# A change to a kernel

A Trainium2 kernel in raw Bass. Each change is traced through the code before it is run; then its result is given, and at the end why.

## The inputs

From the reference program:

~~~python
kernel_name = 'mk_early_fusion_d1_tok_img256_r4_9b449a'
~~~

The reference program's inputs, by name, type and shape:

~~~text
x: float32 [128, 64, 64, 1]
txt: float32 [128, 32, 64]
L0_tok_p_w: float32 [3, 32]
L0_tok_p_b: float32 [32]
L0_tok_fw1: float32 [4, 32, 32, 12, 12, 2]
L0_tok_fw2: float32 [4, 32, 32, 12, 12, 2]
L0_tok_w_w: float32 [4, 32, 32]
L0_tok_w_b: float32 [4, 32]
L0_tok_bn_g: float32 [4, 32]
L0_tok_bn_b: float32 [4, 32]
L0_tok_q_w: float32 [32, 1]
L0_tok_q_b: float32 [1]
L0_attn_E: float32 [64, 256]
L0_attn_Dx: float32 [256, 64]
L0_attn_Dy: float32 [256, 64]
L0_ffn_Wr: float32 [64, 8]
L0_ffn_W1s: float32 [64, 256]
L0_ffn_b1s: float32 [256]
L0_ffn_W2s: float32 [256, 64]
L0_ffn_b2s: float32 [64]
L0_ffn_W1p: float32 [8, 64, 256]
L0_ffn_b1p: float32 [8, 256]
L0_ffn_W2p: float32 [8, 256, 64]
L0_ffn_b2p: float32 [8, 64]
~~~

## The kernel

This version passes the check below. Parts that the changes do not touch are left out, as marked.

~~~python
from contextlib import ExitStack
import numpy as np
import concourse.bass as bass
from concourse import mybir
F32 = mybir.dt.float32
ALU = mybir.AluOpType
ACT = mybir.ActivationFunctionType
AX = mybir.AxisListType
P = 128
S = 64
C = 32
G = P // C
PX = S * S
M1 = M2 = 12
KX = 2 * M1
MODES = M1 * M2
HALF = MODES // 2
CH = 512
NCH = PX // CH
NB = 18
EPS = 1e-5
DECAY = 0.97
Y2, YZ, PAIR, DCZ = 0, 2 * NB + 1, 4 * NB + 2, 4 * NB + 13
ACC = DCZ + 2
def shape_constants():
# ... lines 26 to 30 left out
    row = np.zeros((S, 32))
# ... lines 32 to 47 left out
    for g in range(G):
        for s in range(2):
            for a2 in range(2):
                for r in range(4):
                    for b in range(4):
                        p, x = 32 * g + 16 * a2 + 4 * r + b, 16 * r + 4 * (2 * s + a2) + b
                        c, sn = np.cos(ang * x * kx), np.sin(ang * x * kx)
                        for k in range(2):
                            cols, part = slice(16 * k, 16 * k + M1), slice(M1 * k, M1 * k + M1)
# ... lines 57 to 81 left out
    centred = lin.astype(f) - lin.astype(f).mean()
# ... lines 83 to 103 left out
def at_least(eng, sem, value):
    if isinstance(value, int) and value <= 0:
        return
    eng.wait_ge(sem, value)
def walk(eng, n, body, head=2):
# ... lines 109 to 123 left out
class Semaphores:
    def __init__(self, ctx, nc):
        def sem(name):
            return ctx.enter_context(nc.semaphore(name))
        self.in_a = sem("in_a")
        self.in_b = sem("in_b")
        self.par_in = sem("par_in")
        self.const_in = sem("const_in")
        self.u_in0 = sem("u_in0")
# ... lines 133 to 135 left out
        self.y_in0 = sem("y_in0")
        self.y_in1 = sem("y_in1")
        self.bn_done = sem("bn_done")
        self.tr_done = sem("tr_done")
        self.vt_ready = sem("vt_ready")
        self.fy_done = sem("fy_done")
# ... lines 142 to 144 left out
        self.fx_done = sem("fx_done")
        self.sp_ready = sem("sp_ready")
        self.sp_out0 = sem("sp_out0")
        self.sp_out1 = sem("sp_out1")
        self.w_in = sem("w_in")
# ... lines 150 to 154 left out
        self.y_out0 = sem("y_out0")
        self.y_out1 = sem("y_out1")
        self.ix_done = sem("ix_done")
        self.s_ready = sem("s_ready")
# ... lines 159 to 167 left out
        self.step = sem("step")
        self.aggr = sem("aggr")
        self.pe_step = sem("pe_step")
        self.act_step = sem("act_step")
# ... lines 172 to 210 left out
        self.pj_in = sem("pj_in")
        self.lx_done = sem("lx_done")
        self.lx_ready = sem("lx_ready")
# ... lines 214 to 219 stand in the diff
    nc.gpsimd.sem_clear(sems.range)
    nc.all_engine_barrier()
class Chain:
    def __init__(self, eng, sem, base=0):
        self.eng, self.sem, self.base, self.n = eng, sem, base, 0
    def then(self, ins):
        self.n += 1
        ins.then_inc(self.sem, 1)
        self.eng.wait_ge(self.sem, self.base + self.n)
# ... lines 229 to 260 left out
    rows, turned = slice(64 * k, 64 * k + C), slice(64 * k + C, 64 * k + 2 * C)
# ... lines 262 to 279 left out
def image_phase(nc, sems, K, images, isp, fw, par, d):
    s = sems
    B = K["images"]
    with ExitStack() as ctx:
        def sb(name, shape):
            return ctx.enter_context(nc.sbuf_tensor("im_" + name, shape, F32))
        px, vt, at, sx = sb("u", [P, PX]), sb("vt", [P, G, 1024]), sb("at", [P, 2, C, 32]), sb("sx", [P, 6, B])
        raw, ct, signed = sb("raw", [P, C * MODES]), sb("ct", [P, 2, HALF]), sb("signed", [P, 2, C])
        lift, rows_x, mid, dc = sb("lift", [4, P]), sb("rows", [P, 4]), sb("mid", [P, 2]), sb("dc", [1, B])
        ps = ctx.enter_context(nc.psum_tensor("im_ps", [P, 2, 4, CH], F32))
        gram, wflat, view = K["gram"], K["mixw"][:, :, :].rearrange("p m r -> p (m r)"), spectra(K)
        block = ctx.enter_context(nc.Block())
# ... lines 292 to 336 left out
        def _(pool):
            pool.wait_ge(s.in_b, 16)
            nc.gpsimd.tensor_copy(view[:, :, 1], ct[:, 1].rearrange("p (x e o) -> p e x o", e=6, o=1).broadcast_to([P, 6, M1, B]))\
                .then_inc(s.xm_a, 1)
# ... lines 341 to 443 left out
    B = K["images"]
# ... lines 445 to 456 left out
        rows = slice(C * g, C * g + C)
# ... lines 458 to 461 left out
        rows = slice(C * g, C * g + C)
# ... lines 463 to 488 left out
    ve = nc.vector
    B = K["images"]
# ... lines 491 to 563 left out
def norm_vector(nc, dve, s, K, B, first, scale_bias, w, t, st, ones, ps, between=None):
    ve = nc.vector
# ... lines 566 to 575 left out
        c.then(ve.scalar_tensor_tensor(out=gram[:, 0:1], in0=gram[:, 3:4], scalar=-1.0 / PX, in1=gram[:, 0:1],
                                       op0=ALU.mult, op1=ALU.add))
# ... lines 578 to 603 left out
    c.then(ve.scalar_tensor_tensor(out=t[:, 13:14], in0=t[:, 3:4], scalar=1.0 / PX, in1=K["w_b"][:, 0:1],
                                   op0=ALU.mult, op1=ALU.add))
# ... lines 606 to 641 left out
        block = vt[:, k // 32, C * (k % 32):C * (k % 32) + C]
        ins = nc.tensor.matmul(ps[C * (k % 4):C * (k % 4) + C, :], block, block, start=(k < 4), stop=(k >= P - 4))
    return ins
def modes_window(K, i):
    B = K["images"]
# ... lines 647 to 650 left out
def layer_phase(nc, sems, tag, K, V, n, images, par, fw, layer, scale_bias):
# ... lines 652 to 654 left out
    with ExitStack() as ctx:
        v = ctx.enter_context(nc.sbuf_tensor(f"p_v{tag}", [P, 3, PX], F32))
        vt = ctx.enter_context(nc.sbuf_tensor(f"p_vt{tag}", [P, G, 1024], F32))
        at = ctx.enter_context(nc.sbuf_tensor(f"p_at{tag}", [P, 2, C, 32], F32))
        sp = ctx.enter_context(nc.sbuf_tensor(f"p_sp{tag}", [P, G, 6, 32], F32))
        st = ctx.enter_context(nc.sbuf_tensor(f"p_t{tag}", [P, 2, 16, C, 2], F32))
        yt = ctx.enter_context(nc.sbuf_tensor(f"p_yt{tag}", [P, 6, G, C], F32))
        ps = ctx.enter_context(nc.psum_tensor(f"p_ps{tag}", [P, 2, 4, CH], F32))
# ... lines 663 to 666 left out
        w_in = [s.mixw_in, s.w_tmp, s.mix_low, s.mix_high]
        u_in, u_out = [s.u_in0, s.u_in1], [s.u_out0, s.u_out1, s.u_out2, s.u_in2]
        loads, before = (2, 4) if first else (1, 0)
# ... lines 670 to 680 left out
        block = ctx.enter_context(nc.Block())
# ... lines 682 to 723 left out
        def _(pool):
            for i in range(n - 1):
                pool.wait_ge(s.sp_ready, i + 2)
                for j in range(2):
                    for k in range(2):
                        nc.gpsimd.tensor_copy(view[64 * k:64 * k + 64, :, j, :, G * i:G * i + G],
                                              sp[64 * j:64 * j + 64, :, :, 16 * k:16 * k + M1].rearrange("p g k x -> p k x g"))\
                            .then_inc(s.sx_done, 1)
                pool.wait_ge(s.sx_done, 4 * i + 4)
                if 1 <= i < 1 + PIECES:
                    pool.wait_ge(w_in[(i - 1) % 4], 16 * ((i - 1) // 4 + 1))
                    for piece in range(2 * (i - 1), 2 * (i - 1) + 2):
                        turn_weights(pool, s.w_fix, K, piece)
                    pool.wait_ge(s.w_fix, 4 * i)
# ... lines 738 to 897 left out
def last_phase(nc, sems, K, L, V, n, par, layer, scale_bias, d, h_img, project, spread):
    s = sems
    B = G * n
    NV = 9
    scale, bias = scale_bias
    with ExitStack() as ctx:
        def sb(name, shape):
            return ctx.enter_context(nc.sbuf_tensor("l_" + name, shape, F32))
# ... lines 906 to 908 left out
        ps = ctx.enter_context(nc.psum_tensor("l_ps", [P, 8, CH], F32))
# ... lines 910 to 915 left out
        sy, hb = xf[:, 4 * PX:4 * PX + 16 * B], v[5]
# ... lines 917 to 923 left out
        block = ctx.enter_context(nc.Block())
        @block.gpsimd
        def _(pool):
            nc.gpsimd.memset(L["ones"][:, :], 1.0).then_inc(s.yo_zero, 1)
        @block.sync
        def _(eng):
# ... lines 930 to 950 left out
            hv = h_img.rearrange("n g (r a m) -> (n g) a r m", r=4, a=4)
# ... lines 952 to 1029 left out
            nc.tensor.matmul(ps[:, 7, 1:2], L["ones"][:, :], qs[0:C, 1:2], start=True, stop=True).then_inc(s.wq_done, 1)
# ... lines 1031 to 1082 left out
def operator(nc, ctx, sems, d, h_img):
    B = d["x"].shape[0]
    n = B // G
    layers = d["w_w"].shape[0]
    def sb(name, shape, c=ctx):
        return c.enter_context(nc.sbuf_tensor("k_" + name, shape, F32))
# ... lines 1089 to 1105 left out
    par = {"w_w": d["w_w"], "w_b": d["w_b"], "bn_g": d["bn_g"], "bn_b": d["bn_b"]}
# ... lines 1107 to 1109 left out
    for name, shape in (("lift_px", [P, P]), ("lift_st", [P, 4])):
# ... lines 1111 to 1124 left out
def token_constants(T, D):
    t = np.arange(T)
    gap = t[None, :] - 1 - t[:, None]
    decay = np.where(gap >= 0, np.float64(DECAY) ** np.maximum(gap, 0), 0.0)
    return {"decay": decay.astype(np.float32)}
def norm_statistics(nc, chain, st, w, eps):
    ve = nc.vector
    me, se, mo, so = (st[:, :, j] for j in (1, 2, 4, 5))
    chain.then(ve.tensor_tensor(w[:, 0], me, mo, ALU.add))
    chain.then(ve.tensor_tensor(w[:, 1], me, mo, ALU.subtract))
    chain.then(ve.tensor_tensor(w[:, 2], se, so, ALU.add))
    chain.then(ve.tensor_scalar(w[:, 0], w[:, 0], 0.5, None, ALU.mult))
    chain.then(ve.scalar_tensor_tensor(out=w[:, 1], in0=w[:, 1], scalar=0.25, in1=w[:, 1], op0=ALU.mult, op1=ALU.mult))
    chain.then(ve.scalar_tensor_tensor(out=w[:, 2], in0=w[:, 2], scalar=1.0 / S, in1=eps, op0=ALU.mult, op1=ALU.add))
# ... lines 1139 to 1236 stand in the diff
    for half in range(2):
        rows = slice(D * half, D * half + D)
        eng.dma_start(X["w1"][rows, 0, :], d["W1s"]).then_inc(done, 16)
        eng.dma_start(X["w1"][rows, 1:, :], d["W1p"].rearrange("e d f -> d e f")).then_inc(done, 16)
        eng.dma_start(X["units"][rows, :], d["eye"][0:D, 0:D]).then_inc(done, 16)
    eng.dma_start(X["w2"][:, 0], d["W2s"].rearrange("(t p) d -> p t d", p=P)).then_inc(done, 16)
    for e in range(E):
        eng.dma_start(X["w2"][:, 1 + e], d["W2p"][e].rearrange("(t p) d -> p t d", p=P)).then_inc(done, 16)
    with nc.allow_non_contiguous_dma("biases to partitions"):
# ... lines 1246 to 1274 stand in the diff
                pe.wait_ge(s.vt_ready, i + 1)
                at_least(pe, s.u_in0, 2 * i)
# ... lines 1277 to 1285 stand in the diff
                pe.wait_ge(s.u_in0, 2 * i + 2)
                pe.wait_ge(s.u_in1, 2 * i + 2)
# ... lines 1288 to 1299 stand in the diff
                if i >= 1:
# ... lines 1301 to 1363 stand in the diff
            for sweep in range(5):
                c.then(ve.scalar_tensor_tensor(out=sm[:, 1:T], in0=sg[:, 0:T - 1], scalar=DECAY, in1=us[:, 1:T],
                                               op0=ALU.mult, op1=ALU.add))
                c.then(ve.tensor_scalar(sg[:, :], sm[:, :], 1e12, 1.0, ALU.mult, ALU.min))
# ... lines 1368 to 1377 stand in the diff
        body(k, k % 2, k // 2)
    if n > HEAD + 2:
        with eng.Fori(HEAD // 2, n // 2 - 1) as m:
            body(2 * m, 0, m)
# ... lines 1382 to 1388 stand in the diff
    n, HT, CT = B // NB, 4 * T, NB * T
    READ, VALUE, ROW = (slice(NB * j, NB * j + NB) for j in range(3))
    NORM = 10
    with ExitStack() as ctx:
        def sb(name, shape):
            return ctx.enter_context(nc.sbuf_tensor("at_" + name, shape, F32))
        cf = sb("cf", [P, 2, 2, CT])
        x = sb("x", [P, 2, 2, CT])
        hb = sb("h", [T, 2, NB, D])
        sc = sb("sc", [T, CT])
        lat = sb("lat", [P, 2, HT])
        y = sb("y", [P, 2, CT])
        vr = sb("vr", [T, NB, D])
        e2 = sb("e2", [T, NB, D])
        e2t = sb("e2t", [P, 2, HT])
        le = sb("le", [T, 2, NB, D])
# ... lines 1405 to 1410 stand in the diff
        ps_t = ctx.enter_context(nc.psum_tensor("at_pt", [P, CH], F32))
        ps_y = [ctx.enter_context(nc.psum_tensor(f"at_py{b}", [P, CH], F32)) for b in range(2)]
        ps_v = ctx.enter_context(nc.psum_tensor("at_pv", [T, CH], F32))
        logits = [t[0:T, HT:HT + 4 * 8] for t in (ps_t, ps_l)]
        cf_in, h_in, le_in, e_out = [s.u_in0, s.u_in1], [s.y_in0, s.y_in1], [s.sp_out0, s.sp_out1], [s.u_out0, s.u_out1]
        block = ctx.enter_context(nc.Block())
        def valid(step):
            return not isinstance(step, int) or 0 <= step < n
        def every_second(t, h):
# ... lines 1420 to 1427 stand in the diff
                    for q in range(2):
# ... lines 1429 to 1443 stand in the diff
            gp = nc.gpsimd
            def scale(j, par, r):
                pool.wait_ge(cf_in[par], 32 * r + 32)
# ... lines 1447 to 1460 stand in the diff
        @block.scalar
        def _(act):
            def normed(out, src, par, cols, sem):
# ... lines 1464 to 1467 left out
            def body(k, par, r):
                act.wait_ge(s.aggr, k + 1)
                nc.scalar.activation(w[:, par, 4], w[:, par, 3], ACT.Sqrt).then_inc(s.act_step, 1)
                if valid(k + 1):
                    act.wait_ge(s.t2_done, k + 2)
                    nc.scalar.copy(lat[:, 1 - par, :], ps_l[:, 0:HT]).then_inc(s.a2_ready, 1)
                j = k - 1
                if valid(j):
                    act.wait_ge(s.wq_ready, k + 1)
                    normed(vr, vr, par, VALUE, s.hq_done)
                j = k - 3
                if valid(j):
                    act.wait_ge(s.tt_done, j + 1)
                    at_least(act, e_out[1 - par], 32 * (r - 2 + par))
                    nc.scalar.copy(e2t[:, 1 - par, :], ps_t[:, 0:HT]).then_inc(s.t_ready, 1)
                if valid(k):
                    act.wait_ge(s.ix_done, k + 1)
                    at_least(act, s.hq_ready, k)
                    nc.scalar.copy(vr[:, :, :].rearrange("t b d -> t (b d)"), ps_v[:, :]).then_inc(s.yo_ready, 1)
                if valid(j):
                    act.wait_ge(s.t_ready, j + 1)
                    for h in range(2):
                        act.dma_start(e2t_dram[:, bass.ds(CT * j + HT * h, HT)], e2t[D * h:D * h + D, 1 - par, :]).then_inc(e_out[1 - par], 16)
                j = k - 2
                if valid(j):
                    act.wait_ge(s.wq_ready, k + 1)
                    normed(e2, hb[:, par], par, ROW, s.pw_done)
                j = k - 3
                if valid(j):
                    act.wait_ge(s.um_done, j + 1)
                    for h in range(2):
                        nc.scalar.copy(W["gate"][:, bass.ds(NB * j + 4 * h, 4), :], logits[h].rearrange("p (b e) -> p b e", b=4))\
                            .then_inc(s.sp_ready, 1)
                j = k - 1
                if valid(j):
                    act.wait_ge(s.hq_ready, j + 1)
                    nc.scalar.copy(W["h2"][:, bass.ds(NB * j, NB), :], hb[:, 1 - par]).then_inc(s.uo_ready, 1)
            act.wait_ge(s.t2_done, 1)
            nc.scalar.copy(lat[:, 0, :], ps_l[:, 0:HT]).then_inc(s.a2_ready, 1)
# ... lines 1507 to 1510 left out
        def _(dve):
            ve = nc.vector
            def stats(src, cols, sem):
                for b in range(NB):
                    ve.bn_stats(st[:, cols.start + b, :], src[:, b, :]).then_inc(sem, 1)
            def scan(j, par):
                for q in range(2):
                    dve.wait_ge(s.a_ready, 2 * j + q + 1)
                    at_least(dve, s.fy_done, 2 * (j - 1))
# ... lines 1520 to 1531 stand in the diff
                for h in range(2):
                    dve.wait_ge(s.mix_done, 4 * k + 2 * q + h + 1)
                    ve.scalar_tensor_tensor(out=every_second(y[:, q, :], h), in0=(ps_y, ps_s)[q][h][:, 0:HT].rearrange("p (i t) -> p i t", t=T),
                                            scalar=0.0, in1=every_second(x[:, par, q, :], h), op0=ALU.max, op1=ALU.mult).then_inc(s.mix_low, 1)
            def body(k, par, r):
                if valid(k):
                    dve.wait_ge(s.fx_done, k + 1)
                    stats(ps_a[:, :].rearrange("t (b d) -> t b d", b=NB), READ, s.vt_ready)
                if valid(k - 2):
                    dve.wait_ge(s.hq_ready, k - 1)
                    stats(hb[:, par], ROW, s.st_done)
                if valid(k - 1):
# ... lines 1544 to 1554 stand in the diff
                    dve.wait_ge(s.vt_ready, NB * (k + 1))
                at_least(dve, s.st_done, min(NB * (2 * k - 1), 2 * NB * n) if isinstance(k, int) else NB * (2 * k - 1))
                c = Chain(dve, s.step, NORM * k)
                norm_statistics(nc, c, st, w[:, par], eps[:, :])
                dve.sem_inc(s.aggr, 1)
                c.then(ve.tensor_scalar(eps[:, VALUE], w[:, par, 3, READ], EPS, None, ALU.mult))
                dve.wait_ge(s.act_step, k + 1)
                c.then(ve.reciprocal(w[:, par, 5], w[:, par, 4]))
                c.then(ve.scalar_tensor_tensor(out=w[:, par, 1], in0=w[:, par, 0], scalar=-1.0, in1=w[:, par, 5], op0=ALU.mult, op1=ALU.mult))
                dve.sem_inc(s.wq_ready, 1)
# ... lines 1565 to 1569 left out
            ve.memset(st[:, :, :], 0.0).then_inc(s.w_fix, 1)
            ve.memset(w[:, :, :, :], 1.0).then_inc(s.w_fix, 1)
            ve.memset(eps[:, :], EPS).then_inc(s.w_fix, 1)
            dve.wait_ge(s.w_fix, 3)
# ... lines 1574 to 1580 stand in the diff
            def scores(j, par):
                pe.wait_ge(s.bn_done, 2 * j + 2)
                at_least(pe, s.mix_low, 4 * (j - 1))
                at_least(pe, s.s_ready, 2 * j)
                pe.nop(nofuse=True)
                for q in range(2):
# ... lines 1587 to 1591 left out
                    ins.then_inc(s.fy_done, 1)
            def reads(j, par, r, between):
                pe.wait_ge(le_in[par], 16 * r + 16)
# ... lines 1595 to 1597 left out
                for q in range(2):
                    pe.wait_ge(s.s_ready, 2 * j + q + 1)
# ... lines 1600 to 1614 left out
                    nc.tensor.matmul((ps_y, ps_s)[q][h][:, 0:HT], W["DyT"][rows, P * q:P * q + P], lat[rows, par, :], start=True, stop=True)\
# ... lines 1616 to 1642 left out
                            ins = nc.tensor.matmul(ps_t[D * h:D * h + D, T * i:T * i + T], e2[:, 4 * h + i, :], W["eye"][0:T, 0:T],
                                                   start=True, stop=True)
# ... lines 1645 to 1651 left out
                            ins = nc.tensor.matmul(ps_v[:, D * b:D * b + D], y[:, q, T * b:T * b + T], W["ET"][:, q, :],
                                                   start=(q == 0), stop=(q == 1))
# ... lines 1654 to 1662 left out
                            ins = nc.tensor.matmul(logits[h][:, 8 * i:8 * i + 8], e2t[rows, 1 - par, T * i:T * i + T], W["Wr"][rows, :],
                                                   start=True, stop=True)
# ... lines 1665 to 1668 left out
def gate_phase(nc, sems, W, d, gates):
    s = sems
    T, B, D = W["e"].shape
    E = 8
    with ExitStack() as ctx:
        def sb(name, shape):
            return ctx.enter_context(nc.sbuf_tensor("g_" + name, shape, F32))
# ... lines 1676 to 1682 left out
        pt = [ctx.enter_context(nc.psum_tensor(f"g_pt{b}", [P, CH], F32)) for b in range(2)]
        pb = [ctx.enter_context(nc.psum_tensor(f"g_pb{b}", [T, CH], F32)) for b in range(4)]
        gate = W["gate"]
        block = ctx.enter_context(nc.Block())
# ... lines 1687 to 1695 left out
        def _(eng):
            eng.dma_start(b2s[:, :], d["b2s"].rearrange("(o d) -> o d", o=1).broadcast_to([T, D])).then_inc(s.in_a, 16)
            eng.wait_ge(s.w_fix, 1)
            for b in range(16):
                eng.dma_start(b2[E * b:E * b + E, b, :], d["b2p"]).then_inc(s.w_in, 16)
            store_gates(eng, 0, s.y_out0)
        @block.gpsimd
        def _(pool):
            nc.gpsimd.memset(b2[:, :, :], 0.0).then_inc(s.w_fix, 1)
        @block.scalar
        def _(act):
            act.wait_ge(s.aggr, 1)
            nc.scalar.activation(p[:, :, :], q[:, :, :], ACT.Exp).then_inc(s.act_step, 1)
            store_gates(act, 1, s.y_out1)
        @block.tensor
        def _(pe):
            pe.wait_ge(s.w_in, 256)
            pe.wait_ge(s.aggr, 2)
            for t in range(B // 16):
                at_least(pe, s.vt_ready, t - 1)
                nc.tensor.transpose(pt[t % 2][:, 0:T], gate[:, 16 * t:16 * t + 16, :].rearrange("p b e -> p (b e)"),
                                    W["eye"][0:T, 0:T]).then_inc(s.tr_done, 1)
                pe.wait_ge(s.vt_ready, t + 1)
                at_least(pe, s.st_done, 2 * t - 2)
                for hh in range(2):
                    ins = nc.tensor.matmul(pb[2 * (t % 2) + hh][:, :], mt[:, t, :],
                                           b2[:, 8 * hh:8 * hh + 8, :].rearrange("p b d -> p (b d)"), start=True, stop=True)
                ins.then_inc(s.fx_done, 1)
        @block.vector
        def _(dve):
# ... lines 1726 to 1754 left out
            h2 = W["h2"]
# ... lines 1756 to 1766 left out
def expert_phase(nc, sems, W, X, out, e2t_dram, gates):
    s = sems
    T, B, D = W["e"].shape
    E, NB = 8, 4
    n, CT = B // NB, NB * T
    TILES = 2 * (E + 1)
    with ExitStack() as ctx:
        def sb(name, shape, dt=F32):
            return ctx.enter_context(nc.sbuf_tensor("x_" + name, shape, dt))
        w1, w2, b1, units = X["w1"], X["w2"], X["b1"], X["units"]
        et = sb("et", [P, 2, CT])
# ... lines 1778 to 1784 left out
        block = ctx.enter_context(nc.Block())
# ... lines 1786 to 1807 left out
        def _(act):
            def body(i, par, r, last):
                for j in range(TILES):
                    t = TILES * i + j
                    act.wait_ge(s.fy_done, t + 1)
                    if j % 2 == 0 and not (isinstance(i, int) and i == 0 and j < 6):
                        act.wait_ge(s.fx_done, (E + 1) * i + j // 2 - 2)
                    nc.scalar.activation(ht[:, j % 6, :], ps_h[(2 * par + j) % 4][:, 0:CT], ACT.Gelu,
                                         bias=b1[:, j // 2, j % 2:j % 2 + 1]).then_inc(s.a_ready, 1)
            walk(act, n, body)
# ... lines 1818 to 1849 left out
        def _(pe):
# ... lines 1851 to 1864 left out
            def outputs(i, par, e):
# ... lines 1866 to 1877 left out
                ins.then_inc(s.fx_done, 1)
            def turn(i, par):
                pe.wait_ge(s.s_ready, i + 1)
# ... lines 1881 to 1899 left out
def tokens(nc, ctx, sems, d, h_img, out):
    B, L, D = d["txt"].shape
    T = S + L
    def sb(name, shape, c=ctx):
# ... lines 1904 to 1935 stand in the diff
    expert_phase(nc, sems, W, X, out, e2t_dram, gates)
    end_phase(nc, sems)
def program(nc, d, out):
    B = d["x"].shape[0]
    h_img = nc.dram_tensor("image_rows", (B // G, G, PX), F32).ap()
    with ExitStack() as ctx:
        sems = Semaphores(ctx, nc)
        with ExitStack() as c:
            operator(nc, c, sems, d, h_img)
        tokens(nc, ctx, sems, d, h_img, out)
# ... lines 1946 to 1948 left out
def kernel(**inputs):
# ... lines 1950 to 1954 left out
    B, L, D = inputs["txt"].shape
# ... lines 1956 to 1965 left out
~~~

## The check

Each version is built for the chip and then run in the instruction-level simulator with its race detector on. The run must end, and the outputs must be finite and agree with the reference within bounds. A version can fail by a data race, a semaphore race, a deadlock, NaN or inf, wrong values, a read of memory that it has not written, or a refusal by the build. The simulator fills memory that was never written with NaN and refuses most reads of bytes that still belong to an earlier tile. The race detector takes semaphore waits and drains, with what follows from them, as order. Queue order serves between TensorE's matmuls and transposes, except in the row-tile case below; on another engine it does not order a compute instruction's write after an earlier compute instruction's read, whatever the distance. It also counts as data races, when nothing orders them, two engines on one PSUM bank and 32-partition quadrant, reads included; two matmuls from different row tiles of one tiling mode into one bank and quadrant; and two Pool instructions in which different Q7 cores both read or both write the same 16 partitions, the cores being counted from each operand's start partition. A wait on an engine's compute instruction covers its earlier compute instructions. Most reads of SBUF or PSUM bytes last written under another tensor's name are refused, padding included.

## Change 1, to the kernel above

~~~diff
--- before.py
+++ after.py
@@ -214,6 +214,19 @@
         self.lx_out = sem("lx_out")
         self.lx_in = sem("lx_in")
         self.wq_ready = sem("wq_ready")
+        self.eye_in = sem("eye_in")
+        self.dx_in = sem("dx_in")
+        self.dy_in = sem("dy_in")
+        self.dx_ready = sem("dx_ready")
+        self.dy_ready = sem("dy_ready")
+        self.dx_turned = sem("dx_turned")
+        self.dy_turned = sem("dy_turned")
+        self.dxt_ready = sem("dxt_ready")
+        self.scale_ready = sem("scale_ready")
+        self.scale_turned = sem("scale_turned")
+        self.sums_in = sem("sums_in")
+        self.coef_ready = sem("coef_ready")
+        self.dk_ready = sem("dk_ready")
         self.px_done = sem("px_done")
         self.range = range(self.in_a.num, self.px_done.num + 1)
 def end_phase(nc, sems):
@@ -1139,98 +1152,6 @@
     chain.then(ve.tensor_tensor(w[:, 3], w[:, 1], w[:, 2], ALU.add))
 def spread_over(ap, D):
     return ap.rearrange("p (n o) -> p n o", o=1).broadcast_to([ap.shape[0], ap.shape[1], D])
-def token_norm_phase(nc, sems, W, h_img, txt, d, le_dram):
-    s = sems
-    h = W["e"]
-    T, B, D = h.shape
-    halves = (slice(0, B // 2), slice(B // 2, B))
-    with ExitStack() as ctx:
-        le = ctx.enter_context(nc.sbuf_tensor("t_le", [T, B, D], F32))
-        w = ctx.enter_context(nc.sbuf_tensor("t_w", [T, 6, B], F32))
-        raw = ctx.enter_context(nc.sbuf_tensor("t_raw", [P, 2, 2, D], F32))
-        rawy = ctx.enter_context(nc.sbuf_tensor("t_rawy", [P, 2, 2, D], F32))
-        rowy = ctx.enter_context(nc.sbuf_tensor("t_rowy", [P, 4], F32))
-        rawe = ctx.enter_context(nc.sbuf_tensor("t_rawe", [D, 2, P], F32))
-        ps = ctx.enter_context(nc.psum_tensor("t_ps", [P, 6, P], F32))
-        block = ctx.enter_context(nc.Block())
-        @block.sync
-        def _(eng):
-            for half, done in zip(halves, (s.in_a, s.in_b)):
-                eng.dma_start(h[0:S, half], h_img.rearrange("n g (t d) -> t (n g) d", d=D)[:, half]).then_inc(done, 16)
-                eng.dma_start(h[S:T, half], txt.rearrange("b t d -> t b d")[:, half]).then_inc(done, 16)
-            for side in range(2):
-                eng.dma_start(raw[:, :, side], d["Dx"].rearrange("(q p) d -> p q d", p=P)).then_inc(s.w_in, 16)
-                eng.dma_start(rawy[:, :, side], d["Dy"].rearrange("(q p) d -> p q d", p=P)).then_inc(s.w_in, 16)
-            eng.dma_start(rawe[:, :, :], d["E"].rearrange("d (q n) -> d q n", q=2)).then_inc(s.w_in, 16)
-            eng.dma_start(W["decay"][:, :], d["decay"]).then_inc(s.const_in, 16)
-            eng.wait_ge(s.const_in, 16)
-            for g, half in enumerate(halves):
-                eng.wait_ge(s.aggr, 7 + g)
-                eng.dma_start(le_dram[:, half], le[:, half, :]).then_inc(s.y_out0, 16)
-            eng.wait_ge(s.y_out0, 32)
-        @block.tensor
-        def _(pe):
-            pe.wait_ge(s.w_in, 80)
-            pe.wait_ge(s.wq_ready, 1)
-            for q in range(2):
-                nc.tensor.transpose(ps[:, q, :], raw[:, q].rearrange("p h d -> p (h d)"), W["eye"][:, :])
-            for q in range(2):
-                nc.tensor.transpose(ps[:, 2 + q, :], rawy[:, q].rearrange("p h d -> p (h d)"), W["eye"][:, :])
-            for q in range(2):
-                ins = nc.tensor.transpose(ps[:, 4 + q, 0:D], rawe[:, q, :], W["eye"][0:D, 0:D])
-            ins.then_inc(s.pe_step, 1)
-        @block.scalar
-        def _(act):
-            for g, half in enumerate(halves):
-                act.wait_ge(s.aggr, 1 + g)
-                nc.scalar.activation(le[:, half], h[:, half], ACT.Square).then_inc(s.act_step, 1)
-            for g, half in enumerate(halves):
-                act.wait_ge(s.aggr, 3 + g)
-                nc.scalar.activation(w[:, 4, half], w[:, 3, half], ACT.Sqrt).then_inc(s.act_step, 1)
-            for g, half in enumerate(halves):
-                act.wait_ge(s.aggr, 5 + g)
-                nc.scalar.activation(w[:, 5, half], w[:, 2, half], ACT.Sqrt).then_inc(s.act_step, 1)
-        @block.vector
-        def _(dve):
-            ve = nc.vector
-            c = Chain(dve, s.step)
-            c.then(ve.memset(W["ones"][:, :], 1.0))
-            rows = rawy[:, :, :, :].rearrange("p q h d -> p (q h) d")
-            dve.wait_ge(s.w_in, 80)
-            c.then(ve.tensor_reduce(rowy[:, :], rows, AX.X, ALU.add))
-            c.then(ve.tensor_scalar(rowy[:, :], rowy[:, :], 1.0 / D, None, ALU.mult))
-            c.then(ve.tensor_tensor(rows, rows, spread_over(rowy[:, :], D), ALU.subtract))
-            dve.sem_inc(s.wq_ready, 1)
-            dve.wait_ge(s.pe_step, 1)
-            c.then(ve.tensor_copy(W["DxT"][:, :], ps[:, 0:2, :].rearrange("p q n -> p (q n)")))
-            c.then(ve.tensor_copy(W["DyT"][:, :], ps[:, 2:4, :].rearrange("p q n -> p (q n)")))
-            c.then(ve.tensor_copy(W["ET"][:, :, :], ps[:, 4:6, 0:D]))
-            for half, done in zip(halves, (s.in_a, s.in_b)):
-                dve.wait_ge(done, 32)
-                c.then(ve.tensor_reduce(w[:, 0, half], h[:, half], AX.X, ALU.add))
-                c.then(ve.tensor_scalar(w[:, 0, half], w[:, 0, half], 1.0 / D, None, ALU.mult))
-                c.then(ve.tensor_tensor(h[:, half], h[:, half], spread_over(w[:, 0, half], D), ALU.subtract))
-                dve.sem_inc(s.aggr, 1)
-            for g, half in enumerate(halves):
-                dve.wait_ge(s.act_step, 1 + g)
-                c.then(ve.tensor_reduce(w[:, 3, half], le[:, half], AX.X, ALU.add))
-                c.then(ve.tensor_scalar(w[:, 3, half], w[:, 3, half], 1.0 / D, EPS, ALU.mult, ALU.add))
-                dve.sem_inc(s.aggr, 1)
-            for g, half in enumerate(halves):
-                w1, w2, w3 = (w[:, j, half] for j in (1, 2, 3))
-                dve.wait_ge(s.act_step, 3 + g)
-                c.then(ve.reciprocal(w1, w[:, 4, half]))
-                c.then(ve.tensor_scalar(w3, w3, EPS, None, ALU.subtract))
-                c.then(ve.tensor_tensor(w2, w1, w1, ALU.mult))
-                c.then(ve.tensor_tensor(w2, w2, w3, ALU.mult))
-                c.then(ve.tensor_scalar(w2, w2, EPS, None, ALU.add))
-                dve.sem_inc(s.aggr, 1)
-                c.then(ve.tensor_tensor(h[:, half], h[:, half], spread_over(w1, D), ALU.mult))
-            for g, half in enumerate(halves):
-                dve.wait_ge(s.act_step, 5 + g)
-                c.then(ve.reciprocal(w[:, 3, half], w[:, 5, half]))
-                c.then(ve.tensor_tensor(le[:, half], h[:, half], spread_over(w[:, 3, half], D), ALU.mult))
-                dve.sem_inc(s.aggr, 1)
 def expert_weights(nc, eng, X, d, done):
     D = d["Wr"].shape[0]
     E = X["w1"].shape[1] - 1
@@ -1246,29 +1167,41 @@
         eng.dma_start(X["b1"][:, 0, :], d["b1s"].rearrange("(t p) -> p t", p=P)).then_inc(done, 16)
         eng.dma_start(X["b1"][:, 1:, :].rearrange("p e t -> p (e t)"), d["b1p"].rearrange("e (t p) -> p (e t)", p=P)).then_inc(done, 16)
     return 16 * (6 + 1 + E + 2)
-def update_phase(nc, sems, W, X, d, usum):
+def update_phase(nc, sems, W, X, d, h_img, txt, usum, coef):
     s = sems
-    T, B, D = W["e"].shape
+    h = W["e"]
+    T, B, D = h.shape
     n, CT = B // 8, 4 * T
+    quarters = [slice(B // 4 * g, B // 4 * g + B // 4) for g in range(4)]
+    rows_in = (s.in_a, s.in_b, s.y_in0, s.y_in1)
     with ExitStack() as ctx:
-        et = ctx.enter_context(nc.sbuf_tensor("up_et", [P, 2, CT], F32))
-        row = ctx.enter_context(nc.sbuf_tensor("up_row", [P, n // 2, CT], F32))
+        def sb(name, shape):
+            return ctx.enter_context(nc.sbuf_tensor("up_" + name, shape, F32))
+        et = sb("et", [P, 2, CT])
+        row = sb("row", [P, n // 2, CT])
+        rawx, rawy, rawe = sb("rawx", [P, 2, 2, D]), sb("rawy", [P, 2, 2, D]), sb("rawe", [D, 2, P])
+        mid = sb("mid", [P, 2, 4])
+        st, w, eps = sb("st", [T, B, 6]), sb("w", [T, 7, B]), sb("eps", [T, B])
+        dxt, ones = sb("dxt", [P, 2 * P]), sb("ones", [P, 32])
+        rt, us, sg, sm, cf = sb("rt", [B, T]), sb("us", [B, T]), sb("sg", [B, T]), sb("sm", [B, T]), sb("cf", [B, 2, T])
         pt = ctx.enter_context(nc.psum_tensor("up_t", [P, 2, CH], F32))
         pu = ctx.enter_context(nc.psum_tensor("up_u", [P, 2, 2, CH], F32))
         pr = ctx.enter_context(nc.psum_tensor("up_r", [P, 2, CH], F32))
         block = ctx.enter_context(nc.Block())
-        def tokens_of(i, h, q):
-            return W["x"][:, q, :].rearrange("p (i r h t) -> p i h r t", r=4, h=2, t=T)[:, i, h]
+        def tokens_of(i, side, q):
+            return W["x"][:, q, :].rearrange("p (i r h t) -> p i h r t", r=4, h=2, t=T)[:, i, side]
         def image_pairs(t):
             return t.rearrange("p (r t) -> p r t", r=4)
         @block.tensor
         def _(pe):
             def turned(i):
+                if i % 4 == 0:
+                    pe.wait_ge(rows_in[i // 4], 32)
                 at_least(pe, s.vt_ready, i - 1)
                 pe.nop(nofuse=True)
                 for r in range(4):
                     at = 8 * i + 2 * r
-                    ins = nc.tensor.transpose(pt[:, i % 2, T * r:T * r + T], W["e"][:, at:at + 2, :].rearrange("t b d -> t (b d)"),
+                    ins = nc.tensor.transpose(pt[:, i % 2, T * r:T * r + T], h[:, at:at + 2, :].rearrange("t b d -> t (b d)"),
                                               W["eye"][0:T, 0:T])
                 ins.then_inc(s.tr_done, 1)
             def products(i):
@@ -1277,9 +1210,9 @@
                 at_least(pe, s.u_in1, 2 * i)
                 pe.nop(nofuse=True)
                 for q in range(2):
-                    for h in range(2):
-                        rows = slice(D * h, D * h + D)
-                        ins = nc.tensor.matmul(pu[:, h, q, 0:CT], W["DxT"][rows, P * q:P * q + P], et[rows, i % 2, :],
+                    for side in range(2):
+                        rows = slice(D * side, D * side + D)
+                        ins = nc.tensor.matmul(pu[:, side, q, 0:CT], dxt[rows, P * q:P * q + P], et[rows, i % 2, :],
                                                start=True, stop=True)
                 ins.then_inc(s.fy_done, 1)
             def sums(i):
@@ -1288,12 +1221,24 @@
                 at_least(pe, s.sp_ready, i // 2 - 1)
                 pe.nop(nofuse=True)
                 for q in range(2):
-                    for h in range(2):
-                        at = 32 * (2 * (i % 2) + h)
-                        ins = nc.tensor.matmul(image_pairs(pr[at:at + 32, i // 2 % 2, 0:CT]), W["ones"][:, :], tokens_of(i, h, q),
+                    for side in range(2):
+                        at = 32 * (2 * (i % 2) + side)
+                        ins = nc.tensor.matmul(image_pairs(pr[at:at + 32, i // 2 % 2, 0:CT]), ones[:, :], tokens_of(i, side, q),
                                                start=(q == 0), stop=(q == 1))
                 ins.then_inc(s.fx_done, 1)
+            pe.wait_ge(s.eye_in, 16)
+            pe.wait_ge(s.dx_ready, 1)
+            for q in range(2):
+                ins = nc.tensor.transpose(pu[:, 0, q, CT:CH], rawx[:, q].rearrange("p h d -> p (h d)"), W["eye"][:, :])
+            ins.then_inc(s.dx_turned, 1)
+            pe.wait_ge(s.dy_ready, 1)
+            for q in range(2):
+                nc.tensor.transpose(pu[:, 1, q, CT:CH], rawy[:, q].rearrange("p h d -> p (h d)"), W["eye"][:, :])
+            for q in range(2):
+                ins = nc.tensor.transpose(pt[:, q, CT:CT + D], rawe[:, q, :], W["eye"][0:D, 0:D])
+            ins.then_inc(s.dy_turned, 1)
             turned(0)
+            pe.wait_ge(s.dxt_ready, 1)
             for i in range(n):
                 if i + 1 < n:
                     turned(i + 1)
@@ -1301,63 +1246,91 @@
                     sums(i - 1)
                 products(i)
             sums(n - 1)
+            pe.wait_ge(s.scale_ready, 1)
+            pe.wait_ge(s.sp_ready, n // 2)
+            nc.tensor.transpose(pr[:, 0, 0:T], w[:, 5, :], W["eye"][0:T, 0:T]).then_inc(s.scale_turned, 1)
         @block.scalar
         def _(act):
-            for i in range(n):
-                act.wait_ge(s.fy_done, i + 1)
-                for q in range(2):
-                    nc.scalar.activation(tokens_of(i, 0, q), image_pairs(pu[:, 0, q, 0:CT]), ACT.Relu).then_inc(s.u_in0, 1)
-        @block.vector
-        def _(dve):
-            ve = nc.vector
+            for side in range(2):
+                act.dma_start(rawx[:, :, side], d["Dx"].rearrange("(q p) d -> p q d", p=P)).then_inc(s.dx_in, 16)
+            act.dma_start(W["eye"][:, :], d["eye"]).then_inc(s.eye_in, 16)
+            for side in range(2):
+                act.dma_start(rawy[:, :, side], d["Dy"].rearrange("(q p) d -> p q d", p=P)).then_inc(s.dy_in, 16)
+            act.dma_start(rawe[:, :, :], d["E"].rearrange("d (q n) -> d q n", q=2)).then_inc(s.dy_in, 16)
+            act.dma_start(W["decay"][:, :], d["decay"]).then_inc(s.const_in, 16)
+            for half in range(2):
+                act.dma_start(W["Wr"][D * half:D * half + D, :], d["Wr"]).then_inc(s.const_in, 16)
             def turned_out(i):
-                dve.wait_ge(s.tr_done, i + 1)
-                at_least(dve, s.fy_done, i - 1)
-                ve.tensor_copy(et[:, i % 2, :], pt[:, i % 2, 0:CT]).then_inc(s.vt_ready, 1)
-            def sums_out(j):
-                dve.wait_ge(s.fx_done, 2 * j + 2)
-                ve.tensor_copy(row[:, j, :], pr[:, j % 2, 0:CT]).then_inc(s.sp_ready, 1)
+                act.wait_ge(s.tr_done, i + 1)
+                at_least(act, s.fy_done, i - 1)
+                nc.scalar.copy(et[:, i % 2, :], pt[:, i % 2, 0:CT]).then_inc(s.vt_ready, 1)
             turned_out(0)
             for i in range(n):
                 if i + 1 < n:
                     turned_out(i + 1)
+                act.wait_ge(s.fy_done, i + 1)
+                for q in range(2):
+                    nc.scalar.activation(tokens_of(i, 0, q), image_pairs(pu[:, 0, q, 0:CT]), ACT.Relu).then_inc(s.u_in0, 1)
+            act.wait_ge(s.aggr, 1)
+            nc.scalar.activation(w[:, 4], w[:, 3], ACT.Sqrt).then_inc(s.act_step, 1)
+            act.wait_ge(s.aggr, 2)
+            nc.scalar.activation(w[:, 4], w[:, 2], ACT.Sqrt).then_inc(s.act_step, 1)
+        @block.vector
+        def _(dve):
+            ve = nc.vector
+            c = Chain(dve, s.step)
+            def centred(raw, k):
+                rows = raw[:, :, :, :].rearrange("p q h d -> p (q h) d")
+                c.then(ve.tensor_reduce(mid[:, k, :], rows, AX.X, ALU.add))
+                c.then(ve.tensor_scalar(mid[:, k, :], mid[:, k, :], 1.0 / D, None, ALU.mult))
+                return ve.tensor_tensor(rows, rows, spread_over(mid[:, k, :], D), ALU.subtract)
+            def stats(i):
+                if i % 4 == 0:
+                    dve.wait_ge(rows_in[i // 4], 32)
+                for b in range(8 * i, 8 * i + 8):
+                    ve.bn_stats(st[:, b, :], h[:, b, :]).then_inc(s.bn_done, 1)
+            def sums_out(j):
+                dve.wait_ge(s.fx_done, 2 * j + 2)
+                ve.tensor_copy(row[:, j, :], pr[:, j % 2, 0:CT]).then_inc(s.sp_ready, 1)
+            c.then(ve.memset(ones[:, :], 1.0))
+            c.then(ve.memset(eps[:, :], EPS))
+            dve.wait_ge(s.dx_in, 32)
+            centred(rawx, 0).then_inc(s.dx_ready, 1)
+            dve.wait_ge(s.dy_in, 48)
+            centred(rawy, 1).then_inc(s.dy_ready, 1)
+            dve.wait_ge(s.dx_turned, 1)
+            ve.tensor_copy(dxt[:, :].rearrange("p (q n) -> p q n", q=2), pu[:, 0, :, CT:CH]).then_inc(s.dxt_ready, 1)
+            dve.wait_ge(s.dy_turned, 1)
+            c.then(ve.tensor_copy(W["DyT"][:, :].rearrange("p (q n) -> p q n", q=2), pu[:, 1, :, CT:CH]))
+            c.then(ve.tensor_copy(W["ET"][:, :, :], pt[:, :, CT:CT + D]))
+            stats(0)
+            for i in range(n):
                 dve.wait_ge(s.fy_done, i + 1)
                 for q in range(2):
                     ve.tensor_scalar(tokens_of(i, 1, q), image_pairs(pu[:, 1, q, 0:CT]), 0.0, None, ALU.max).then_inc(s.u_in1, 1)
                 if i >= 2 and i % 2 == 0:
                     sums_out(i // 2 - 1)
+                if i + 1 < n:
+                    stats(i + 1)
+            dve.wait_ge(s.bn_done, B)
+            norm_statistics(nc, c, st, w, eps[:, :])
+            dve.sem_inc(s.aggr, 1)
+            c.then(ve.tensor_scalar(w[:, 0], w[:, 3], EPS, None, ALU.subtract))
             sums_out(n // 2 - 1)
-        @block.sync
-        def _(eng):
-            loaded = expert_weights(nc, eng, X, d, s.w_in)
-            eng.wait_ge(s.sp_ready, n // 2)
-            rows = usum.rearrange("(j c r h) t -> c h j r t", c=2, r=4, h=2)
-            for c in range(2):
-                for h in range(2):
-                    at = 32 * (2 * c + h)
-                    eng.dma_start(rows[c, h:h + 1], row[at:at + 1].rearrange("p j (r t) -> p j r t", r=4)).then_inc(s.y_out0, 16)
-            eng.wait_ge(s.y_out0, 64)
-            eng.wait_ge(s.w_in, loaded)
-def decay_phase(nc, sems, usum, coef):
-    s = sems
-    B, T = usum.shape
-    with ExitStack() as ctx:
-        us = ctx.enter_context(nc.sbuf_tensor("d_us", [B, T], F32))
-        sg = ctx.enter_context(nc.sbuf_tensor("d_sg", [B, T], F32))
-        sm = ctx.enter_context(nc.sbuf_tensor("d_sm", [B, T], F32))
-        cf = ctx.enter_context(nc.sbuf_tensor("d_cf", [B, 2, T], F32))
-        block = ctx.enter_context(nc.Block())
-        @block.sync
-        def _(eng):
-            eng.dma_start(us[:, :], usum).then_inc(s.in_a, 16)
-            eng.wait_ge(s.aggr, 1)
-            eng.dma_start(coef.rearrange("q b t -> b q t"), cf[:, :, :]).then_inc(s.y_out0, 16)
-            eng.wait_ge(s.y_out0, 16)
-        @block.vector
-        def _(dve):
-            ve = nc.vector
-            c = Chain(dve, s.step)
-            dve.wait_ge(s.in_a, 16)
+            dve.wait_ge(s.act_step, 1)
+            ve.reciprocal(w[:, 5], w[:, 4]).then_inc(s.scale_ready, 1)
+            dve.wait_ge(s.scale_ready, 1)
+            c.then(ve.tensor_tensor(w[:, 1], w[:, 5], w[:, 5], ALU.mult))
+            c.then(ve.tensor_tensor(w[:, 1], w[:, 1], w[:, 0], ALU.mult))
+            c.then(ve.tensor_scalar(w[:, 2], w[:, 1], EPS, None, ALU.add))
+            dve.sem_inc(s.aggr, 1)
+            dve.wait_ge(s.scale_turned, 1)
+            c.then(ve.tensor_copy(rt[:, :], pr[:, 0, 0:T]))
+            dve.wait_ge(s.act_step, 2)
+            c.then(ve.reciprocal(w[:, 6], w[:, 4]))
+            c.then(ve.tensor_tensor(W["rho"][:, :], w[:, 5], w[:, 6], ALU.mult))
+            dve.wait_ge(s.sums_in, 16)
+            c.then(ve.tensor_tensor(us[:, :], us[:, :], rt[:, :], ALU.mult))
             c.then(ve.tensor_tensor_scan(sg[:, :], us[:, :], us[:, :], 0.0, ALU.max, ALU.max))
             c.then(ve.tensor_scalar(sg[:, :], sg[:, :], 0.0, None, ALU.is_gt))
             c.then(ve.tensor_copy(sm[:, 0:1], us[:, 0:1]))
@@ -1368,10 +1341,29 @@
             c.then(ve.scalar_tensor_tensor(out=sm[:, 1:T], in0=sg[:, 0:T - 1], scalar=DECAY, in1=us[:, 1:T],
                                            op0=ALU.mult, op1=ALU.add))
             c.then(ve.tensor_scalar(sm[:, :], sm[:, :], 1e-12, None, ALU.max))
-            c.then(ve.reciprocal(cf[:, 0, :], sm[:, :]))
-            c.then(ve.tensor_scalar(cf[:, 1, :], cf[:, 0, :], DECAY, None, ALU.mult))
+            c.then(ve.reciprocal(sg[:, :], sm[:, :]))
+            c.then(ve.tensor_scalar(cf[:, 1, :], sg[:, :], DECAY, None, ALU.mult))
             c.then(ve.memset(cf[:, 1, 0:1], 0.0))
-            dve.sem_inc(s.aggr, 1)
+            ve.tensor_tensor(cf[:, 0, :], sg[:, :], rt[:, :], ALU.mult).then_inc(s.coef_ready, 1)
+        @block.sync
+        def _(eng):
+            for g, part in enumerate(quarters):
+                eng.dma_start(h[0:S, part], h_img.rearrange("n g (t d) -> t (n g) d", d=D)[:, part]).then_inc(rows_in[g], 16)
+                eng.dma_start(h[S:T, part], txt.rearrange("b t d -> t b d")[:, part]).then_inc(rows_in[g], 16)
+            loaded = expert_weights(nc, eng, X, d, s.w_in)
+            eng.wait_ge(s.sp_ready, n // 2)
+            rows = usum.rearrange("(j c r h) t -> c h j r t", c=2, r=4, h=2)
+            for k in range(2):
+                for side in range(2):
+                    at = 32 * (2 * k + side)
+                    eng.dma_start(rows[k, side:side + 1], row[at:at + 1].rearrange("p j (r t) -> p j r t", r=4)).then_inc(s.y_out0, 16)
+            eng.wait_ge(s.y_out0, 64)
+            eng.dma_start(us[:, :], usum).then_inc(s.sums_in, 16)
+            eng.wait_ge(s.coef_ready, 1)
+            eng.dma_start(coef.rearrange("q b t -> b q t"), cf[:, :, :]).then_inc(s.y_out1, 16)
+            eng.wait_ge(s.w_in, loaded)
+            eng.wait_ge(s.const_in, 48)
+            eng.wait_ge(s.y_out1, 16)
 HEAD = 6
 def ticks(eng, n, body):
     for k in range(HEAD):
@@ -1382,7 +1374,7 @@
             body(2 * m + 1, 1, m)
     for k in range(max(HEAD, n - 2), n + 3):
         body(k, k % 2, k // 2)
-def attention_phase(nc, sems, W, h_img, txt, coef, le_dram, e2t_dram):
+def attention_phase(nc, sems, W, coef, e2t_dram):
     s = sems
     T, B, D = W["e"].shape
     NB = 8
@@ -1405,6 +1397,7 @@
         st = sb("st", [T, 3 * NB, 6])
         w = sb("w", [T, 2, 6, 3 * NB])
         eps = sb("eps", [T, 3 * NB])
+        dk = sb("dk", [T, 2, NB, T])
         ps_s = [ctx.enter_context(nc.psum_tensor(f"at_ps{b}", [P, CH], F32)) for b in range(2)]
         ps_a = ctx.enter_context(nc.psum_tensor("at_pa", [T, CH], F32))
         ps_l = ctx.enter_context(nc.psum_tensor("at_pl", [P, CH], F32))
@@ -1420,8 +1413,8 @@
             return t.rearrange("p (i h t) -> p h i t", h=2, t=T)[:, h]
         @block.sync
         def _(eng):
-            hv = h_img.rearrange("(n a) g (t d) -> n t (a g) d", a=NB // G, d=D)
-            tv = txt.rearrange("(n b) t d -> n t b d", b=NB)
+            def rows_of(k):
+                return W["h2"][:, bass.ds(NB * k, NB), :]
             def body(k, par, r):
                 if valid(k):
                     at_least(eng, s.bn_done, 2 * (k - 1))
@@ -1429,15 +1422,14 @@
                         eng.dma_start(cf[:, par, q, :], coef[q].rearrange("(n o b) t -> n o (b t)", o=1, b=NB)[k]
                                       .broadcast_to([P, CT])).then_inc(cf_in[par], 16)
                     at_least(eng, s.fx_done, k - 1)
-                    eng.dma_start(le[:, par], le_dram[:, bass.ds(NB * k, NB), :]).then_inc(le_in[par], 16)
+                    eng.dma_start(le[:, par], rows_of(k)).then_inc(le_in[par], 16)
                 j = k - 3
                 if valid(j):
                     at_least(eng, s.uo_ready, j - 1)
                     eng.nop(nofuse=True)
                     at_least(eng, s.pw_done, j - 1)
                     eng.nop(nofuse=True)
-                    eng.dma_start(hb[0:S, 1 - par], hv[j]).then_inc(h_in[1 - par], 16)
-                    eng.dma_start(hb[S:T, 1 - par], tv[j]).then_inc(h_in[1 - par], 16)
+                    eng.dma_start(hb[:, 1 - par], rows_of(j)).then_inc(h_in[1 - par], 16)
             ticks(eng, n, body)
         @block.gpsimd
         def _(pool):
@@ -1447,14 +1439,21 @@
                 for q in range(2):
                     xq = W["x"][:, q, bass.ds(CT * j, CT)]
                     gp.tensor_tensor(xq, xq, cf[:, par, 0, :], ALU.mult).then_inc(s.a_ready, 1)
+            def weighted(j, par):
+                decay = W["decay"][:, :].rearrange("s (o t) -> s o t", o=1).broadcast_to([T, NB, T])
+                at_least(pool, s.s_ready, 2 * (j - 1))
+                gp.tensor_tensor(dk[:, par], decay, spread_over(W["rho"][:, bass.ds(NB * j, NB)], T), ALU.mult).then_inc(s.dk_ready, 1)
             def body(k, par, r):
                 if valid(k + 2):
                     scale(k + 2, par, r + 1)
+                    weighted(k + 2, par)
                 j = k - 1
                 if valid(j):
-                    pool.wait_ge(h_in[1 - par], 32 * (r + par))
+                    pool.wait_ge(h_in[1 - par], 16 * (r + par))
                     pool.wait_ge(s.hq_done, j + 1)
                     gp.tensor_tensor(hb[:, 1 - par], hb[:, 1 - par], vr[:, :, :], ALU.add).then_inc(s.hq_ready, 1)
+            weighted(0, 0)
+            weighted(1, 1)
             scale(0, 0, 0)
             scale(1, 1, 0)
             ticks(pool, n, body)
@@ -1520,12 +1519,12 @@
                     at_least(dve, s.mix_low, 4 * (j - 1))
                     ve.tensor_tensor_scan(x[:, par, q, :], cf[:, par, 1, :], W["x"][:, q, bass.ds(CT * j, CT)], 0.0,
                                           ALU.mult, ALU.add).then_inc(s.bn_done, 1)
-            def decay_scores(j, q):
-                decay = W["decay"][:, :].rearrange("s (o t) -> s o t", o=1).broadcast_to([T, 4, T])
+            def decay_scores(j, par, q):
+                dve.wait_ge(s.dk_ready, j + 1)
                 dve.wait_ge(s.fy_done, 2 * j + q + 1)
                 at_least(dve, s.fx_done, j)
                 ve.tensor_tensor(sc[:, HT * q:HT * q + HT].rearrange("s (b t) -> s b t", b=4),
-                                 ps_s[q][0:T, 0:HT].rearrange("s (b t) -> s b t", b=4), decay, ALU.mult)\
+                                 ps_s[q][0:T, 0:HT].rearrange("s (b t) -> s b t", b=4), dk[:, par, 4 * q:4 * q + 4, :], ALU.mult)\
                     .then_inc(s.s_ready, 1)
             def outputs(k, par, q):
                 at_least(dve, s.ix_done, k)
@@ -1544,11 +1543,11 @@
                     dve.wait_ge(s.yo_ready, k)
                     stats(vr, VALUE, s.st_done)
                 if valid(k + 1):
-                    decay_scores(k + 1, 0)
+                    decay_scores(k + 1, 1 - par, 0)
                 if valid(k):
                     outputs(k, par, 0)
                 if valid(k + 1):
-                    decay_scores(k + 1, 1)
+                    decay_scores(k + 1, 1 - par, 1)
                 at_least(dve, s.hq_done, k - 2)
                 at_least(dve, s.pw_done, k - 3)
                 if valid(k):
@@ -1574,7 +1573,7 @@
             scan(0, 0)
             scan(1, 1)
             for q in range(2):
-                decay_scores(0, q)
+                decay_scores(0, 0, q)
             ticks(dve, n, body)
         @block.tensor
         def _(pe):
@@ -1904,32 +1903,18 @@
         return c.enter_context(nc.sbuf_tensor("w_" + name, shape, F32))
     usum = nc.dram_tensor("update_sums", (B, T), F32).ap()
     coef = nc.dram_tensor("state_coefficients", (2, B, T), F32).ap()
-    le_dram = nc.dram_tensor("normed_rows", (T, B, D), F32).ap()
     e2t_dram = nc.dram_tensor("expert_inputs", (D, B * T), F32).ap()
     gates = nc.dram_tensor("expert_weights", (8, B, T), F32).ap()
     W = {"gate": sb("gate", [T, B, 8]), "Wr": sb("Wr", [P, 8]), "eye": sb("eye", [P, P]), "h2": sb("h2", [T, B, D])}
     W["e"] = W["h2"]
     E, F = d["W1p"].shape[0], d["W1p"].shape[2]
     X = {"w1": sb("w1", [P, E + 1, F]), "w2": sb("w2", [P, E + 1, 2, D]), "b1": sb("b1", [P, E + 1, 2]), "units": sb("units", [P, D])}
-    with nc.Block() as block:
-        @block.sync
-        def _(eng):
-            for half in range(2):
-                eng.dma_start(W["Wr"][D * half:D * half + D, :], d["Wr"]).then_inc(sems.const_in, 16)
-            eng.dma_start(W["eye"][:, :], d["eye"]).then_inc(sems.const_in, 16)
-            eng.wait_ge(sems.const_in, 48)
-    end_phase(nc, sems)
     with ExitStack() as c:
-        for name, shape in (("DxT", [P, 2 * P]), ("DyT", [P, 2 * P]), ("ET", [P, 2, D]), ("decay", [T, T]), ("ones", [P, 32])):
+        for name, shape in (("DyT", [P, 2 * P]), ("ET", [P, 2, D]), ("decay", [T, T]), ("rho", [T, B]), ("x", [P, 2, B * T])):
             W[name] = sb(name, shape, c)
-        token_norm_phase(nc, sems, W, h_img, d["txt"], d, le_dram)
+        update_phase(nc, sems, W, X, d, h_img, d["txt"], usum, coef)
         end_phase(nc, sems)
-        W["x"] = sb("x", [P, 2, B * T], c)
-        update_phase(nc, sems, W, X, d, usum)
-        end_phase(nc, sems)
-        decay_phase(nc, sems, usum, coef)
-        end_phase(nc, sems)
-        attention_phase(nc, sems, W, h_img, d["txt"], coef, le_dram, e2t_dram)
+        attention_phase(nc, sems, W, coef, e2t_dram)
         end_phase(nc, sems)
     gate_phase(nc, sems, W, d, gates)
     end_phase(nc, sems)
~~~

### Trace

1. Hunks in order.
 - `Semaphores`: thirteen new names.
 - `token_norm_phase` removed, and with it `le_dram` and the in-place normalising of `h`.
 - `update_phase`: rows in four quarters on `rows_in`; new tensors rawx, rawy, rawe, mid, st, w, eps, dxt, ones, rt, us, sg, sm, cf. Setup transposes go to spare columns `CT:CH` of `pu` and `CT:CT+D` of `pt`. The turned copies move from Vector to Scalar.
 - Vector: centring, bn_stats, row scales, and the former decay phase; `pr[:, 0, 0:T]` gets one more transpose.
 - Sync: rows, expert weights, sums out and back, coef out.
 - `attention_phase`: `le` and `hb` load from `W["h2"]`; `h_in` counts 16 rather than 32; Pool builds `dk`; `decay_scores` multiplies by it.
 - `tokens`: one phase instead of three, new `rho`, `x` allocated earlier.

2. Shapes. `pu[:, 0, q, CT:CH]` takes a 128-column transpose, so CT = 384 and T = 96. `"(h d)"` over P gives D = 64. `pr[:, 0, 0:T]` takes the transpose of `w[:, 5, :]` on 128 partitions, so B = 128 and n = 16. A quarter is 32 images and four trips of eight cover 32, so `rows_in[i // 4]` at i = 0, 4, 8, 12 matches. PSUM in update is 2 + 4 + 2 = 8 banks.

3. Does attention still fit?
 - Persistent bytes per partition: gate 4096, Wr 32, eye 512, h2 32768, w1 9216, w2 4608, b1 72, units 256 = 51560.
 - Phase set: DyT 1024, ET 512, decay 384, rho 512, x 98304 = 100736.
 - Attention: cf 12288, x 12288, h 4096, sc 3072, lat 3072, y 6144, vr 2048, e2 2048, e2t 3072, le 4096, st 576, w 1152, eps 96, dk 6144 = 60192.
 - Total 212488. The Trainium skill's SBUF page leaves about 208 KiB, 212992 bytes, after the descriptor scratch. The margin is a few hundred bytes: tight, but the sum fits, apart from any padding.

4. Is the algebra kept?
 - Centring Dx over d makes `dxt` times raw h equal Dx times centred h. The positive row scale passes through Relu and enters by `us * rt` and `cf[:, 0] = sg * rt`.
 - Dy is centred as before.
 - `le` is now raw rows; the scale r1·r2 is `rho`, multiplied into `dk` along s, the partition of the score. The missing row mean adds a constant over d, which the centred Dy cancels and the READ variance does not see.
 - `hb` was raw image and text rows, and raw `h2` holds the same. Values close.

5. Row scales. `norm_statistics` leaves `w[:, 3]` = var + EPS; `w[:, 0]` becomes var. `w[:, 4]` is rewritten by Scalar only after aggr 2, which follows the reciprocal through `scale_ready`. The transpose of `w[:, 5]` waits `scale_ready` and `sp_ready` 8, so bank 0 of `pr` is free of earlier reads. Closes.

6. Setup on TensorE, first part. `eye_in` 16 and `dx_ready` 1 precede the rawx transposes into the two banks `pu[:, 0, q]`; `dx_turned` follows. `rawe` is covered because `dy_ready` comes after `dy_in` 48. The dxt copy waits `dx_turned`; PE writes `pu[:, 1, q]` and `pt` meanwhile, which are other banks. `pe.wait_ge(s.dxt_ready, 1)` precedes `products(0)`, so the side-0 banks are safe.

7. Setup, second part. PE writes `pu[:, 1, q, CT:CH]`, then `pt[:, q, CT:CT + D]`, and increments `dy_turned`. Vector waits `dy_turned` 1 and then runs `ve.tensor_copy(W["DyT"]..., pu[:, 1, :, CT:CH])` and `ve.tensor_copy(W["ET"][:, :, :], pt[:, :, CT:CT + D])`. Each increments only `s.step`, which only Vector waits on here. What holds PE off these banks until the copies end?
 - `turned(0)` follows at once. It waits `rows_in[0]` 32, a DMA count; `at_least(pe, s.vt_ready, -1)` is empty. It then transposes into `pt[:, 0, 0:T]` onwards, which is the bank the ET copy reads on partitions 0–63 at columns 384–447 for q = 0.
 - The wait on `dxt_ready` comes after `turned(0)` and is met by the copy before DyT, so it orders neither copy.
 - `turned(1)` has `vt_ready` 0, also empty, and writes bank 1 of `pt`, the q = 1 half of the ET read.
 - Finding: a TensorE write and a VectorE read lie in one bank and quadrant with no path between them.

8. The same question for `pu`. `products(0)` waits `vt_ready` 1, which Scalar raises from `turned_out(0)`; `u_in0` and `u_in1` are asked for 0. None involves Vector's DyT copy. Its side-1 matmuls write `pu[:, 1, q, 0:CT]`, the banks that copy reads. This pair is also unordered. Only `products(1)`, through `u_in1` 2, comes after both copies.

9. Third pair: Scalar's `nc.scalar.copy(et[:, 0, :], pt[:, 0, 0:CT])` waits `tr_done` 1 and can meet Vector's ET read on bank 0. Read against read counts too. The columns are disjoint in every pair, but the Trainium skill's PSUM page says a collision goes by bank × quadrant, not address, and that a different address in the same bank still collides. The check counts two engines there as a data race.

10. Does an indirect path exist? Vector's signals after the copies, apart from `step`, are `bn_done`, `u_in1`, `sp_ready`, `aggr`, `scale_ready` and `coef_ready`. None is waited on by PE with a positive value before `products(1)`. The row DMAs on sync wait for nothing of Vector's. The order is absent in the printed code, whichever side happens to run first.

11. Attention, briefly. `h_in[1 - par]` at `16 * (r + par)`: at k = 1, j = 0, 16; at k = 2, j = 1, 16; at k = 7, j = 6, 64. These match one load each. Scalar writes h2 rows j after `hq_ready` j + 1, which follows the hb load. The earlier `le` load of those rows is covered if `reads` feeds the statistics of its step, whose lines are partly left out. `dk` slot reuse waits `s_ready` 2(j − 1), which means step j − 2 has been read. `weighted(0)` and `weighted(1)` precede the first `decay_scores`, so no cycle appears.

12. Weighing. Space is narrow but adds up, values and counts agree, and no deadlock is found. The unordered pairs of steps 7 to 9 arise on every run because no semaphore links the ET and DyT copies to PE. The first met is `turned(0)` against the ET copy on bank 0 of `pt`. The forecast is a data race through a PSUM bank conflict.

Verdict before the run: it fails with a data race (chance of passing: 8 in 100).

### Result

The version failed with a data race.

~~~text
PsumBankConflict: PSUM bank conflict (core 0): DVE READ(up_t) and the earlier PE WRITE(up_t) both use PSUM bank 0, partitions 0-31, and nothing orders them: the earlier instruction is PE instruction #40442 and engine DVE is only synchronized with PE instructions through #40438.
Prior Instruction I-10928 :  PE Matmult out=[dt.float32@up_t_set+288:[[1024, 128], [1, 96]]] in=[dt.float32@w_eye_set:[[128, 96], [1, 96]], dt.float32@w_h2_set+384:[[8192, 96], [1, 128]]] start_tensor_calc=True stop_tensor_calc=True is_transpose=True tile_size=(128, 128) tile_position=(0, 0)  update:S[tr_done]++1
Current Instruction I-11407 : DVE TensorCopy wait:S[step]>=7 out=[dt.float32@w_ET_set:[[128, 128], [1, 128]]] in=[dt.float32@up_t_set+384:[[1024, 128], [512, 2], [1, 64]]]  update:S[step]++1
~~~

## Trying a fix

Step 7 found it: instruction #40442 is the fourth transpose of `turned(0)`, writing `up_t` columns from 288 in bank 0, which the ET copy reads from 384. DVE knows PE only through #40438. PE must await both copies before `turned(0)`, which also closes steps 8 and 9.

~~~diff
--- before.py
+++ after.py
@@ -1238,6 +1238,6 @@
                 ins = nc.tensor.transpose(pt[:, q, CT:CT + D], rawe[:, q, :], W["eye"][0:D, 0:D])
             ins.then_inc(s.dy_turned, 1)
+            pe.wait_ge(s.dxt_ready, 2)
             turned(0)
-            pe.wait_ge(s.dxt_ready, 1)
             for i in range(n):
                 if i + 1 < n:
@@ -1303,5 +1303,5 @@
             dve.wait_ge(s.dy_turned, 1)
             c.then(ve.tensor_copy(W["DyT"][:, :].rearrange("p (q n) -> p q n", q=2), pu[:, 1, :, CT:CH]))
-            c.then(ve.tensor_copy(W["ET"][:, :, :], pt[:, :, CT:CT + D]))
+            ve.tensor_copy(W["ET"][:, :, :], pt[:, :, CT:CT + D]).then_inc(s.dxt_ready, 1)
             stats(0)
             for i in range(n):
~~~

The second `dxt_ready` increment comes from the ET copy, behind the DyT copy, so PE, and Scalar through `tr_done`, start after both reads. No cycle arises: the copies need only `dx_turned` and `dy_turned`, raised earlier. Leaving ET off the chain shifts no count, since `Chain` numbers its own steps. The main risk is a second fault in `attention_phase`, whose `reads` is partly left out; its printed waits close. Chance of passing: 85 in 100.

The patched version passed the check.

The check no longer reports the pair in the message, nor any other pair of steps 7 to 9; the patched version was not run on a chip. The patch cures the fault: one wait covers `turned(0)` and, behind it, `products(0)` and Scalar's copy. It gives up the overlap of `turned(0)` with Vector's copies. The forecast's "need only `dx_turned` and `dy_turned`" is false: the ET copy also waits for `step` 7. Its remark on `reads` rested on left-out lines.

## Why change 1 failed

The deciding rule is on the Trainium skill's PSUM page and in the check: two engines collide by bank and quadrant, whatever the columns. Before the change `token_norm_phase` used its own `t_ps`, with no later TensorE write to it, and `end_phase` closed it. A chip is exposed too: the page measures a TensorE write overlapping a VectorE read as `PSUM_COLLISION`, mostly with wrong data for the reader. Whether the two overlap in time here was not run.

The trace in hindsight. Step 7 decided it, and step 12 named the very pair in the message. These statements are false:
- Step 7, "on partitions 0–63": the ET copy reads `pt[:, :, CT:CT + D]`, 128 partitions, as the message prints.
- Step 8, "Only `products(1)`": `sums(0)` runs before it and already waits for `u_in1` 2.
- Step 10, no positive wait "before `products(1)`": the same wait in `sums(0)` is one.
- Step 12, "no semaphore links the ET and DyT copies to PE": `u_in1` 2 does, but only from `sums(0)` on, which is too late for the pairs of steps 7 to 9.

The space sum of step 3 recounts to 212488, and the patched version, with the same tensors, shows that it fits. The further pairs of steps 8 and 9 are not named by the message; in the patched version the wait for `dxt_ready` 2 stands before all of them. Step 11's `le` coverage rested on left-out lines.

To carry over. When setup results are parked in spare columns of PSUM banks that a pipeline's first trips write or read from another engine, check that those accesses are ordered after the evacuating copy. Slot waits that are empty on the first trips give no order, and disjoint columns do not separate two engines in one bank and quadrant.
